# A change to a kernel

A Trainium2 kernel in Tile. Each change is traced through the code before it is run; then its result is given, and at the end why.

## The inputs

From the reference program:

~~~python
kernel_name = 'mk_sandwich_d1_jaxref_r4_e464f4'
def setup_inputs(seed: int=0):
    np.random.seed(seed)
    _w = jnp.asarray
    def _L0_attn_setup():
        import jax, jax.numpy as jnp
        import numpy as np
        EPS = 1e-06
        N_HEADS = 16
        def _stable_softmax(x):
            x_max = jax.lax.stop_gradient(jnp.max(x, axis=-1, keepdims=True))
            exp_x = jnp.exp(jnp.clip(x - x_max, -50.0, 50.0))
            return exp_x / (jnp.sum(exp_x, axis=-1, keepdims=True) + EPS)
        key = jax.random.key(seed)
        k1, k2, k3 = jax.random.split(key, 3)
        B, S, D = (2, 512, 256)
        x = jax.random.normal(k1, (B, S, D), dtype=jnp.float32)
        Wqkv = jax.random.normal(k2, (3 * D, D), dtype=jnp.float32) * 0.02
        Wout = jax.random.normal(k3, (D, D), dtype=jnp.float32) * (0.02 / np.sqrt(2))
        return {'x': x, 'Wqkv': Wqkv, 'Wout': Wout}
    _L0_attn_in = _L0_attn_setup()
    def _L0_ffn_setup():
        import jax, jax.numpy as jnp
        import numpy as np
        D_IN, D_HID = (256, 1024)
        def _ternary(key, shape):
            return jax.random.randint(key, shape, -1, 2).astype(jnp.float32)
        def _tlin(x, w, s):
            return jnp.einsum('bsi,oi->bso', x, w) * s
        key = jax.random.key(seed)
        ks = jax.random.split(key, 12)
        inv = lambda fan: 1.0 / np.sqrt(fan).astype(np.float32)
        return {'x': jax.random.normal(ks[0], (4, 512, D_IN), dtype=jnp.float32), 'w1_w': _ternary(ks[1], (D_HID, D_IN)), 'w1_s': jax.random.uniform(ks[2], (D_HID,), dtype=jnp.float32) * inv(D_IN), 'w2_w': _ternary(ks[3], (D_HID, D_IN)), 'w2_s': jax.random.uniform(ks[4], (D_HID,), dtype=jnp.float32) * inv(D_IN), 'h1_w': _ternary(ks[5], (D_HID, D_HID)), 'h1_s': jax.random.uniform(ks[6], (D_HID,), dtype=jnp.float32) * inv(D_HID), 'h2_w': _ternary(ks[7], (D_HID, D_HID)), 'h2_s': jax.random.uniform(ks[8], (D_HID,), dtype=jnp.float32) * inv(D_HID), 'w3_w': _ternary(ks[9], (D_IN, D_HID)), 'w3_s': jax.random.uniform(ks[10], (D_IN,), dtype=jnp.float32) * inv(D_HID)}
    _L0_ffn_in = _L0_ffn_setup()
    _d = {'L0_attn_x': _L0_attn_in['x'], 'L0_attn_Wqkv': _L0_attn_in['Wqkv'], 'L0_attn_Wout': _L0_attn_in['Wout'], 'L0_ffn_w1_w': _L0_ffn_in['w1_w'], 'L0_ffn_w1_s': _L0_ffn_in['w1_s'], 'L0_ffn_w2_w': _L0_ffn_in['w2_w'], 'L0_ffn_w2_s': _L0_ffn_in['w2_s'], 'L0_ffn_h1_w': _L0_ffn_in['h1_w'], 'L0_ffn_h1_s': _L0_ffn_in['h1_s'], 'L0_ffn_h2_w': _L0_ffn_in['h2_w'], 'L0_ffn_h2_s': _L0_ffn_in['h2_s'], 'L0_ffn_w3_w': _L0_ffn_in['w3_w'], 'L0_ffn_w3_s': _L0_ffn_in['w3_s']}
    _x0 = _d['L0_attn_x']
    _d['L0_attn_x'] = jax.random.normal(jax.random.fold_in(jax.random.key(seed), 1), (4, 1024, 256), dtype=_x0.dtype)
    del _x0
    return _d
~~~

## The kernel

This version passes the check below. Parts that the changes do not touch are left out, as marked.

~~~python
import math
from collections import deque
from contextlib import ExitStack
import concourse.bass as bass
import concourse.tile as tile
from concourse import mybir
from concourse.masks import make_identity
from concourse._compat import with_exitstack
F32 = mybir.dt.float32
F32R = mybir.dt.float32r
BF16 = mybir.dt.bfloat16
I32 = mybir.dt.int32
# ... lines 13 to 16 left out
P = 128
HEADS = 16
DH = 16
SLOT = 32
HPG = P // SLOT
NG = HEADS // HPG
# ... lines 23 to 35 left out
NQ = 512
WIDE = 1024
TPQ = NQ // P
SLOTS = 4
@with_exitstack
def tile_attention_ffn_block(ctx: ExitStack, tc: tile.TileContext, x, wqk, wv, wo, w1, w1s, w2, w2s, h1, h1s, h2, h2s, w3, w3s, out):
    nc = tc.nc
    B, S, D = x.shape
    bad = ctx.enter_context(tc.tile_pool(name="flag", bufs=1)).tile([1, 1], I32, name="bad")
    tile_fast(tc, x, wqk, wv, wo, w1, w1s, w2, w2s, h1, h1s, h2, h2s, w3, w3s, out, bad)
    failed = nc.values_load(bad[0:1, 0:1], min_val=0, max_val=1 << 24)
    with tc.If(failed > 0):
        tile_general(tc, x, wqk, wv, wo, w1, w1s, w2, w2s, h1, h1s, h2, h2s, w3, w3s, out)
class Step:
    def __init__(self, run, gap=0, tensor=True, heavy=False, work=0):
        self.run, self.gap, self.tensor, self.heavy, self.work = run, gap, tensor, heavy, work
        self.ready, self.patient = lambda: True, heavy
class Norms:
    def __init__(self, nc, const, small):
        self.nc, self.small = nc, small
        self.minus_half = const.tile([P, TPQ], F32, name="minus_half")
        nc.vector.memset(self.minus_half, -0.5)
    def gather(self, tiles, i0=0, mv=None):
        nc = self.nc
        if mv is None:
            mv = self.small.tile([P, TPQ, 2], F32, tag="mv", name="mv")
        for i, t in enumerate(tiles):
            st = self.small.tile([P, 6], F32, tag="st", name="st")
            nc.vector.bn_stats(st, t)
            nc.vector.bn_aggr(mv[:, i0 + i, :], st)
        return mv
    def root(self, mv, n=TPQ):
        nc = self.nc
        ve = self.small.tile([P, TPQ], F32, tag="ve", name="ve")
        nc.vector.tensor_scalar(ve[:, :n], mv[:, :n, 1], LN_EPS, None, ALU.add)
        rstd = self.small.tile([P, TPQ], F32, tag="rstd", name="rstd")
        nc.gpsimd.tensor_tensor(rstd[:, :n], ve[:, :n], self.minus_half[:, :n], ALU.pow)
        return mv, rstd
    def stats(self, tiles):
        return self.root(self.gather(tiles), len(tiles))
    def shift(self, stats, n=TPQ):
        mv, rstd = stats
        nb = self.small.tile([P, TPQ], F32, tag="nb", name="nb")
        self.nc.vector.scalar_tensor_tensor(nb[:, :n], mv[:, :n, 0], -1.0, rstd[:, :n], ALU.mult, ALU.mult)
        return rstd, nb
    def scale(self, o, t, shifted, i):
        rstd, nb = shifted
        self.nc.scalar.activation(o, t, AF.Identity, bias=nb[:, i : i + 1], scale=rstd[:, i : i + 1])
    def apply(self, o, t, stats, i):
        mv, rstd = stats
        self.nc.vector.tensor_scalar(o, t, mv[:, i, 0:1], rstd[:, i : i + 1], ALU.subtract, ALU.mult)
@with_exitstack
def tile_fast(ctx: ExitStack, tc: tile.TileContext, x, wqk, wv, wo, w1, w1s, w2, w2s, h1, h1s, h2, h2s, w3, w3s, out, bad):
    nc = tc.nc
    B, S, D = x.shape
    HID = w1.shape[1]
    DC = D // P
    HC = HID // P
    NT = S // P
    NH = S // NQ
    HPT = P // DH
    GPT = HPT // HPG
    const = ctx.enter_context(tc.tile_pool(name="const", bufs=1))
    xpool = ctx.enter_context(tc.tile_pool(name="x", bufs=1))
    small = ctx.enter_context(tc.tile_pool(name="small", bufs=3))
    dram = ctx.enter_context(tc.tile_pool(name="rounded", bufs=1, space=bass.MemoryType.DRAM))
    shuffle = ctx.enter_context(tc.tile_pool(name="shuffle", bufs=2, space=bass.MemoryType.DRAM))
    xs = [xpool.tile([P, NT, D], F32, tag=f"x{b}", name=f"x{b}") for b in range(B)]
    assert EARLY == NH * P
    def pieces(h, view):
        t, n = NH + (TPQ - 1) * h, TPQ * h
        return (slice(n, n + 1), view[:, h : h + 1, :]), (slice(n + 1, n + TPQ), view[:, t : t + TPQ - 1, :])
    def load_x(b, halves=range(NH)):
        view = x[b].rearrange("(t p) d -> p t d", p=P)
# ... lines 110 to 118 left out
    nc.scalar.activation(small.tile([P, 1], F32, tag="warm", name="warm", bufs=1), ones, AF.Exp)
    norms = Norms(nc, const, small)
    weights = {"w1": w1, "w2": w2, "w3": w3, "h1": h1, "h2": h2}
    rows_at_once = {n: WIDE // w.shape[1] for n, w in weights.items()}
    square = ("h1", "h2")
    blocks = [(n, c) for n, w in weights.items() if n not in square for c in range(0, w.shape[0] // P, rows_at_once[n])]
    corners = [(n, c, x) for n in square for c in range(HC // 2) for x in range(2)]
    counts = sum(w.shape[0] * w.shape[1] for w in weights.values()) // (P * WIDE)
    misses = const.tile([P, counts + B * 2], F32, name="misses")
# ... lines 128 to 133 left out
    both = ctx.enter_context(tc.tile_pool(name="both", bufs=1))
    ps = ctx.enter_context(tc.tile_pool(name="ps", bufs=3, space=PSUM))
    ps_acc = ctx.enter_context(tc.tile_pool(name="ps_acc", bufs=1, space=PSUM))
    ps_misc = ctx.enter_context(tc.tile_pool(name="ps_misc", bufs=1, space=PSUM))
    with ExitStack() as actx, ExitStack() as rctx:
# ... lines 139 to 155 left out
        def load_rest():
            def load(out, in_):
                return lambda: nc.sync.dma_start(out=out, in_=in_)
# ... lines 159 to 183 left out
        work = actx.enter_context(tc.tile_pool(name="work", bufs=2, side="right"))
        def misc(name):
            return ps_misc.tile([P, NQ], F32, tag="misc", name=name)
        def round_weights(n, c):
            st = {}
            def rows(w):
                return w[c * P : (c + rows_at_once[n]) * P, :].rearrange("(i p) d -> p i d", p=P)
            def load():
                st["w"] = work.tile([P, WIDE], F32, tag="w", name="w", bufs=1)
                nc.gpsimd.dma_start(out=st["w"].rearrange("p (i d) -> p i d", i=rows_at_once[n]), in_=rows(weights[n]))
            def cast():
                st["r"] = work.tile([P, WIDE], F32R, tag="wr", name="wr", bufs=1)
                nc.gpsimd.tensor_copy(st["r"], st["w"])
                nc.gpsimd.dma_start(out=rows(rounded[n]).bitcast(F32), in_=st["r"].bitcast(F32).rearrange("p (i d) -> p i d", i=rows_at_once[n]))
# ... lines 198 to 202 left out
            def load():
                st["w"] = work.tile([P, WIDE], F32, tag="w", name="w", bufs=1)
                rows = weights[n].rearrange("(j c p) (i x n) -> c x p j i n", j=2, p=P, i=2, x=2)[c, x]
                for j in range(2):
                    nc.gpsimd.dma_start(out=st["w"].rearrange("p (j i n) -> p j i n", j=2, i=2)[:, j], in_=rows[:, j])
            def store(r, k0, k1):
                nc.gpsimd.dma_start(
                    out=factors[n][k0:k1, :, c, x * half : (x + 1) * half].rearrange("k p n -> p k n").bitcast(F32),
                    in_=r.bitcast(F32).rearrange("p (k n) -> p k n", n=half)[:, : k1 - k0],
                )
# ... lines 213 to 231 left out
        def to_scalar(o, i, scale=1.0):
            nc.scalar.activation(o, i, AF.Copy, scale=scale)
        def to_vector(o, i, scale=1.0):
# ... lines 235 to 239 left out
            def gather(h, i):
                def run():
                    st["mv", h] = norms.gather(rows(h)[i : i + 2], i, st.get(("mv", h)))
                return run
            def root(h):
                def run():
                    st["ln", h] = norms.root(st["mv", h])
                return run
            def apply(h, i0):
                def run():
                    if i0 == 0:
                        st["xn"] = work.tile([P, TPQ, D], F32, tag="xn", name="xn", bufs=1)
                    for i in range(i0, i0 + 2):
                        norms.apply(st["xn"][:, i, :], rows(h)[i], st["ln", h], i)
                return run
            def transposes(h, c):
                def run():
                    if h == c == 0:
                        st["xT"] = work.tile([P, DC, S], F32, tag="xT", name=f"xT_{b}", bufs=1)
                    pt = space(f"pt_{b}_{h}_{c}")
                    for i in range(TPQ):
                        nc.tensor.transpose(pt[:, i * P : (i + 1) * P], st["xn"][:, i, c * P : (c + 1) * P], ident)
                    copy(st["xT"][:, c, h * NQ : (h + 1) * NQ], pt)
                return run
            def values(t0):
                def run():
                    pv = space(f"pv_{b}_{t0}").rearrange("p (t d) -> p t d", d=D)
                    for i in range(2):
                        for c in range(DC):
                            by_slots(pv[:, i, :], st["xT"][:, c, (t0 + i) * P : (t0 + i + 1) * P], wv_sb[:, c, :], start=c == 0, stop=c == DC - 1)
                    copy(cv[:, t0 : t0 + 2, :], pv)
# ... lines 271 to 283 left out
                def run():
                    sq = st["sq", w, m] = work.tile([P, NQ], BF16, tag="sq", name="sq", bufs=2)
                    hi = cq[w, m, "hi"][:, h * NQ : (h + 1) * NQ].bitcast(F32)
                    nc.vector.tensor_mul(sq, hi, hi)
# ... lines 288 to 292 left out
                        st["sum"] = work.tile([P, DC], F32, tag="sum", name="sum", bufs=2)
                        st["sum2"] = work.tile([P, DC], BF16, tag="sum2", name="sum2", bufs=2)
                    t = st["sum"][:, m : m + 1]
                    nc.vector.tensor_reduce(t, cq[1, m, "hi"].bitcast(F32), AX.X, ALU.add)
# ... lines 297 to 299 left out
                def run():
                    pn = space(f"pn_{b}_{m}_{h}")
                    for w in range(2):
                        nc.tensor.matmul(pn[SLOT * (2 * m + w) : SLOT * (2 * m + w + 1), :], heads_bf, st["sq", w, m], start=True, stop=True)
                    own = slice(2 * SLOT * m, 2 * SLOT * (m + 1))
                    nc.vector.tensor_reduce(st["norm"][own, TPQ * h : TPQ * (h + 1)], pn[own, :].rearrange("p (t n) -> p t n", n=P), AX.X, ALU.max)
# ... lines 306 to 343 left out
            def copy(u, j, n):
                def run(queue):
                    k = "hi" if (j // 2 == 0 if w == 0 else j % 2 == 0) else "lo"
                    r = (g % GPT) * HPG * DH + (2 * u + n) * DH
                    o = n * ROWS + j * DH
                    queue.dma_start(out=stacks[w, i, u][o : o + DH, c0:c1].bitcast(F32), in_=cq[w, m, k][r : r + DH, c0:c1].bitcast(F32))
                return run
# ... lines 351 to 355 left out
        def stack(b, g):
# ... lines 357 to 360 left out
            steps = few([lambda copy=copy: copy(nc.sync) for w in (1, 0) for copy in copies(g, w)], 4 if g < GPT or later["qk1"] == b else 6)
            steps[0].ready = lambda: g < GPT or later["qk1"] == b
            return steps + [Step(done, 0, False)]
        def slots(b, g, t0=0, t1=NT):
            def run():
                nc.gpsimd.tensor_copy(
                    vaug[g % 2][:, t0:t1, :, 0:DH], cv[:, t0:t1, HPG * DH * g : HPG * DH * (g + 1)].rearrange("p t (h e) -> p t h e", e=DH)
                )
                slotted[g % 2] = b, g, t1
            return run
        stacked, slotted, outstanding = [None] * 2, [None] * 2, []
        tiles = [(b, g, h, c, u) for b in range(B) for g in range(NG) for h in range(NH) for c in range(NT) for u in range(2)]
# ... lines 373 to 423 left out
        def divide_last(g, h, o, top):
            def run():
                both = ps.tile([P, 2, NQ], F32, tag="big", name="po")
# ... lines 427 to 434 left out
            return [Step(run, 1)]
        def ending(b, h, copy):
            st = {}
            def transposes(c):
                def run():
                    if c == 0:
                        st["oT"] = work.tile([P, DC, NQ], F32, tag="oT", name=f"oT_{b}_{h}", bufs=1)
                        st["y"] = (both if h else work).tile([P, TPQ, D], F32, tag="y", name=f"y_{b}_{h}", bufs=1)
# ... lines 443 to 445 left out
                    copy(st["oT"][:, c, :], pt)
                return run
            def project(t0):
                def run():
                    py = misc(f"py_{b}_{h}_{t0}").rearrange("p (t d) -> p t d", d=D)
                    for i in range(2):
                        for c in range(DC):
                            by_slots(py[:, i, :], st["oT"][:, c, (t0 + i) * P : (t0 + i + 1) * P], wo_sb[:, c, :], start=c == 0, stop=c == DC - 1)
                    (copy if b == B - 1 else to_scalar)(st["y"][:, t0 : t0 + 2, :], py)
                return run
            def gather(i):
                def run():
                    st["mv"] = norms.gather([st["y"][:, j, :] for j in range(i, i + 2)], i, st.get("mv"))
                return run
            def root():
# ... lines 461 to 468 stand in the diff
                    xr = xs[b][:, h * TPQ + i : h * TPQ + i + 2, :]
                    nc.vector.tensor_add(xr, xr, st["y"][:, i : i + 2, :])
                return run
            steps = [Step(transposes(c), 1, work=1) for c in range(DC)] + [Step(project(t), 2, heavy=True) for t in range(0, TPQ, 2)]
            tail = (
                [Step(gather(i), 1, False, work=1.6) for i in range(0, TPQ, 2)] + [Step(root, 0, False, work=0.3)]
                + [Step(apply(i), 1, False, work=1.2) for i in range(0, TPQ, 2)] + [Step(residual(i), 1, False, work=1) for i in range(0, TPQ, 2)]
            )
            if b < B - 1:
                return steps + [Step(lambda: side.add(tail), 0, False)]
            return steps + ([Step(open_ffn, 0, False)] if h == NH - 1 else []) + tail
        class Side:
            def __init__(self):
                self.first, self.rest, self.slot = [], [], 0
                self.room = 0.0
                self.tired = False
            def add(self, steps, first=False):
                chain = [list(steps), self.slot]
                (self.first if first else self.rest).append(chain)
                return chain
            def due(self, chain, slot, free):
                step = chain[0][0] if chain[0] else None
                if not step or slot - chain[1] < step.gap or step.tensor and not free:
                    return None
                return step if step.ready() and not (step.patient and self.tired) else None
            def next_tensor(self, slot):
                for steps, at in self.first + self.rest:
                    steps = list(steps)
                    while step := self.due((steps, at), slot, True):
                        if step.tensor:
                            return step
                        at = slot
                        steps.pop(0)
            def next_is_heavy(self):
                step = self.next_tensor(self.slot + 1)
                return step is not None and step.heavy
            def take(self, room=math.inf, spare=0.0):
                self.slot += 1
                free, heavy = True, False
                step = self.next_tensor(self.slot)
                self.room = min(self.room, 0.5) + room - (step.work - step.heavy if step else 0)
                for chain in self.first + self.rest:
                    while (step := self.due(chain, self.slot, free)) and (step.tensor or not step.work or self.room > spare):
# ... lines 512 to 514 left out
                        free = free and not step.tensor
# ... lines 516 to 518 left out
            def flush(self):
                while any(c[0] for c in self.first + self.rest):
                    self.take()
        side = Side()
# ... lines 523 to 528 left out
        def begin(b):
            if b + 1 < B:
# ... lines 531 to 537 left out
                steps = norm[0] + norm[1] + xt[0]
# ... lines 539 to 551 left out
        def unit_end(b, g, h):
# ... lines 553 to 557 left out
            if g == NG - 1:
                last = ending(b, h, to_scalar if (b, h) == (B - 1, NH - 1) else to_vector)
# ... lines 560 to 565 left out
            n, at = g + 2, b
            if n >= NG:
                n, at = n - NG, b + 1
# ... lines 569 to 580 left out
            elif g == NG - 3:
# ... lines 582 to 587 left out
                second[-DC].ready = lambda: not outstanding
                side.add([Step(lambda: None, 3, False)] + prepare(0, to_vector) + second)
            if g == NG - 1:
                begin(b + 1)
        spare = [cq[w, m, k] for m in range(DC) for w in range(2) for k in ("hi", "lo")]
# ... lines 593 to 595 left out
        halves_of = [(b, h) for b in range(B) for h in range(NH)]
        free = deque()
        ffn = {}
        order = (0, 1, 4, 5, 2, 3, 6)
# ... lines 600 to 602 left out
        def load_factor(q):
            if q >= B * 2 * len(order):
                return
            n, k = square[q // len(order) % 2], order[q % len(order)]
            for i, t in enumerate(ring_of[q % SLOTS]):
                nc.sync.dma_start(out=t.bitcast(F32), in_=factors[n][k, :, 2 * i : 2 * i + 2, :].bitcast(F32))
        def open_ffn():
            actx.close()
            fb = ctx.enter_context(tc.tile_pool(name="fb", bufs=1, side="right", reuse_waits="tile"))
            free.extend((fb, f"b{i}") for i in range(14))
            w3_sb = fb.tile([P, HC, D], F32R, name="w3_sb")
# ... lines 614 to 627 stand in the diff
            def rows():
                return [xs[b][:, t, :] for t in range(h * TPQ, (h + 1) * TPQ)]
            def apply(i0):
                def run():
                    if i0 == 0:
                        st["xn"] = both.tile([P, TPQ, D], F32, tag="y", name=f"fxn_{n}", bufs=1)
                        if b:
                            st["to"] = norms.shift(st["ln"])
                    for i in range(i0, i0 + 2):
                        (norms.scale if b else norms.apply)(st["xn"][:, i, :], rows()[i], st["to" if b else "ln"], i)
                return run
            def transposes(c):
                def run():
                    pt = misc(f"fpt_{n}_{c}")
                    for i in range(TPQ):
                        nc.tensor.transpose(pt[:, i * P : (i + 1) * P], st["xn"][:, i, c * P : (c + 1) * P], ident)
                    hi, lo = (t[:, c, :] for t in x_in[h])
# ... lines 645 to 657 stand in the diff
        class Operand:
            def __init__(self, raw, drop=()):
                self.raw, self.hi, self.lo, self.drop = raw, [None] * 2, [None] * 2, drop
            def high(self, i):
                self.hi[i] = Half("hi", F32R)
                nc.scalar.copy(self.hi[i].t, self.raw[i].t)
            def low(self, i):
                self.lo[i] = Half("lo", F32R)
                nc.vector.tensor_sub(self.lo[i].t, self.raw[i].t, self.hi[i].t.bitcast(F32))
                if self.drop:
                    self.raw[i].release()
            def pairs(self, c):
                return [half[c // 2].t[:, c % 2, :] for half in (self.hi, self.lo)]
            def release(self):
                for half in self.hi + self.lo:
                    half.release()
        def subtract(o, a, b):
            nc.vector.tensor_sub(o.t, a.t, b.t)
        def gated(x, steps):
            for h in range(NH):
                for m in range(HC):
                    i, c = m // (HC // 2), m % (HC // 2)
                    if c % 2 == 0:
                        x.setdefault((i, h), []).append(Half("g"))
# ... lines 682 to 693 left out
        class Layer:
            def __init__(self, x, corner, low):
                self.x = x
                self.b11, self.b21, self.b22, self.b12 = (x[at] for at in ((0, 0), (1, 0), (1, 1), (0, 1)))
                self.t2 = []
                self.moving = [corner, low] + [Operand(raw, True) for raw in (self.t2, self.b12, self.b21, self.b11, self.b22)]
                self.moving[2].drop = False
                self.out = {}
            def t1(self, i):
                return lambda: subtract(self.b11[i], self.b12[i], self.b11[i])
            def make2(self, i):
                def run():
                    self.t2.append(Half("t2"))
                    subtract(self.t2[i], self.b22[i], self.b11[i])
                return run
            def make4(self, i):
                def run():
                    subtract(self.b21[i], self.b21[i], self.t2[i])
                    self.t2[i].release()
                return run
            def make3(self, i):
                return lambda: subtract(self.b12[i], self.b22[i], self.b12[i])
            def high(self, k, i):
                return lambda: self.moving[k].high(i)
            def low(self, k, i):
# ... lines 719 to 738 stand in the diff
                        m = HC // 2 * i + 2 * r + j
                        nc.scalar.activation(o.t[:, j, :], (o.t if src is None else src)[:, j, :], AF.Gelu, scale=scale[:, m : m + 1])
                def space(r):
                    at[r] = ps.tile([P, 2, NQ], F32, tag="big", name="ph")
                    return at[r]
                def products(k, r, start):
                    p = at[r]
                    for c in range(HC // 2):
                        for j in range(2):
                            w = ring_of[(q + k) % SLOTS][c // 2][:, c % 2, (2 * r + j) * P : (2 * r + j + 1) * P]
                            for n, half in enumerate(self.moving[k].pairs(c)):
                                nc.tensor.matmul(
                                    p[:, j, :], w, half,
                                    start=start and c == n == 0, stop=c == HC // 2 - 1 and n == 1, skip_group_check=True,
                                )
                    if r:
                        self.moving[k].release()
                        load_factor(q + k + SLOTS)
                def add(n, i, j, r):
                    o = out[n][r]
                    out.setdefault((i, j), []).append(o)
                    nc.vector.tensor_add(o.t, at[r], o.t)
                    gelu(o, i, r)
                def keep_copy(n, r):
                    o = Half(n)
                    out.setdefault(n, []).append(o)
# ... lines 765 to 769 left out
                def branch(r):
                    first[r] = at[r]
                    nc.scalar.copy(space(r), first[r])
                first = {}
                def second(r):
                    p, at[r] = at[r], first[r]
                    products(1, r, False)
                    at[r] = p
                    straight(0, r, first[r])
                def after(g):
                    emit(steps.get(g, ()))
                    emit(extra.get(g, ()))
                space(0), products(0, 0, True), branch(0), after(0)
                space(1), products(0, 1, True), after(1)
                second(0), branch(1), after(2)
                products(2, 0, False), keep_copy("u", 0), after(3)
                second(1), after(4)
                products(2, 1, False), keep_copy("u", 1), after(5)
                for g in range(6, 14):
                    k, r = g // 2, g % 2
                    if k == 5:
                        space(r)
                    products(k, r, k == 5)
                    if k == 3:
                        keep_copy("w", r)
                    elif k == 4:
                        straight(1, r, at[r])
                    else:
# ... lines 798 to 842 stand in the diff
                    emit(after.get(2 * h + t0 // 2, ()))
                    if b == B - 1:
                        ln = norms.stats([z[:, t, :] for t in range(t0, t0 + 2)])
                        for j, t in enumerate(range(t0, t0 + 2)):
                            norms.apply(z[:, t, :], z[:, t, :], ln, j)
                            nc.vector.tensor_add(z[:, t, :], z[:, t, :], xs[b][:, h * TPQ + t, :])
                            for at, tokens in pieces(h, view):
# ... lines 850 to 883 stand in the diff
                st["total"] = small.tile([P, 1], F32, tag="total", name="total")
                nc.vector.tensor_reduce(st["total"], misses, AX.X, ALU.add)
            def run():
                pn = misc("pn")
                nc.tensor.matmul(pn[0:1, 0:1], st["total"], ones, start=True, stop=True)
                nc.vector.tensor_copy(bad, pn[0:1, 0:1])
            return [Step(add, 0, False), Step(run, 4)]
# ... lines 891 to 903 stand in the diff
                for at in ((0, 0), (1, 0), (0, 1), (1, 1)):
# ... lines 905 to 947 stand in the diff
            return ps.tile([P, 2, NQ], F32, tag="big", name=name)[:, 0, :] if alone else misc(name)
        def first_copy(*args):
            (to_scalar if alone else to_vector)(*args)
        norm, xt, qk, v, flags = prologue(0, first_space, first_copy)
        queues = [nc.scalar] + [nc.gpsimd, nc.sync] * 3 + [nc.gpsimd]
        idle = misc("idle")
        for _ in range(WARM):
            nc.tensor.matmul(idle, zeros[:, 0:P], zeros, start=True, stop=True)
        normalise = [steps[: TPQ // 2] for steps in xt]
        for step in norm[0] + normalise[0] + norm[1]:
            step.run()
        for h in range(NH):
            for step in xt[h][TPQ // 2 :]:
                step.run()
            for w, step in zip((1, 0), qk[0][h]):
                if (h, w) == (0, 0):
                    compact(0)
                step.run()
                for i, copy in enumerate(copies(0, w, h * NQ, (h + 1) * NQ)):
                    copy(queues[i % len(queues)])
                if w and h + 1 < NH:
                    for step in normalise[h + 1]:
                        step.run()
# ... lines 971 to 978 left out
        side.add([s for k in blocks for s in round_weights(*k)] + [s for k in corners for s in round_corners(*k)])
        made = seen = weighed = 0
        def make(end):
            nonlocal made
            for k in range(made, min(end, weighed + RING, len(tiles))):
                exponentials(k)
                made = k + 1
# ... lines 986 to 1020 left out
def tile_general(ctx: ExitStack, tc: tile.TileContext, x, wqk, wv, wo, w1, w1s, w2, w2s, h1, h1s, h2, h2s, w3, w3s, out):
    nc = tc.nc
    B, S, D = x.shape
    HID = w1.shape[1]
    DC = D // P
    HC = HID // P
    NT = S // P
    NH = S // NQ
    const = ctx.enter_context(tc.tile_pool(name="gconst", bufs=1))
    small = ctx.enter_context(tc.tile_pool(name="gsmall", bufs=3))
    work = ctx.enter_context(tc.tile_pool(name="gwork", bufs=2))
    one = ctx.enter_context(tc.tile_pool(name="gone", bufs=1))
    ps = ctx.enter_context(tc.tile_pool(name="gps", bufs=2, space=PSUM))
# ... lines 1034 to 1037 left out
    norms = Norms(nc, const, small)
    extra = ident.rearrange("p (i j) -> p i j", j=SLOT)[:, :, DH]
# ... lines 1040 to 1071 left out
        st = norms.stats(src)
# ... lines 1073 to 1081 left out
        st = norms.stats([y[:, i, :] for i in range(TPQ)])
# ... lines 1083 to 1189 left out
def kernel(**inputs):
# ... lines 1191 to 1194 left out
    B, S, D = a["attn_x"].shape
# ... lines 1196 to 1220 left out
~~~

## The check

Each version is built for the chip and then run in the instruction-level simulator with its race detector on. The run must end, and the outputs must be finite and agree with the reference within bounds. A version can fail by a data race, a semaphore race, a deadlock, NaN or inf, wrong values, a read of memory that it has not written, or a refusal by the build. The simulator fills memory that was never written with NaN and refuses most reads of bytes that still belong to an earlier tile. Tile gives a tile its slot at its first write; tiles of one tag take their slots in the order in which the code first writes them, while other ready work may be reordered; a deadlock over slots is found when the kernel is built.

## Change 1, to the kernel above

~~~diff
--- before.py
+++ after.py
@@ -461,8 +461,13 @@
                 st["ln"] = norms.root(st["mv"])
             def apply(i0):
                 def run():
+                    if b == B - 1 and i0 == 0:
+                        st["to"] = norms.shift(st["ln"])
                     for i in range(i0, i0 + 2):
-                        norms.apply(st["y"][:, i, :], st["y"][:, i, :], st["ln"], i)
+                        if b == B - 1:
+                            norms.scale(st["y"][:, i, :], st["y"][:, i, :], st["to"], i)
+                        else:
+                            norms.apply(st["y"][:, i, :], st["y"][:, i, :], st["ln"], i)
                 return run
             def residual(i):
                 def run():
@@ -614,14 +619,14 @@
             homes["w3"] = [w3_sb[:, c, :] for c in range(HC)]
             load_weights("w3")
             ffn["fb"] = fb
-        def norm_steps(tiles, st, gap=1):
+        def norm_steps(tiles, st):
             def gather(i):
                 def run():
                     st["mv"] = norms.gather(tiles()[i : i + 2], i, st.get("mv"))
                 return run
             def root():
                 st["ln"] = norms.root(st["mv"])
-            return [Step(gather(i), gap, False) for i in range(0, TPQ, 2)] + [Step(root, 0, False)]
+            return [Step(gather(i), 1, False) for i in range(0, TPQ, 2)] + [Step(root, 0, False)]
         def prepare(n, copy):
             st = {}
             b, h = halves_of[n]
@@ -645,13 +650,11 @@
                     copy(hi, pt)
                     nc.vector.tensor_sub(lo, pt, hi.bitcast(F32))
                 return run
-            return (
-                norm_steps(rows, st) + [Step(apply(i), 0 if b and i else 1, False) for i in range(0, TPQ, 2)]
-                + [Step(transposes(c), 1 if c or b else 2) for c in range(DC)]
-            )
+            return norm_steps(rows, st) + [Step(apply(i), 1, False) for i in range(0, TPQ, 2)] + [Step(transposes(c), 1 if c else 2) for c in range(DC)]
         class Half:
             def __init__(self, name, dtype=F32):
                 self.at = free.popleft()
+                print("FREE", name, len(free))
                 self.t = self.at[0].tile([P, 2, NQ], dtype, tag=self.at[1], name=name, bufs=1)
             def release(self):
                 free.append(self.at)
@@ -719,20 +722,18 @@
                 return lambda: self.moving[k].low(i)
             def run(self, q, scale, extra):
                 out, at = self.out, {}
-                take = [side.take]
                 hi, lo = self.high, self.low
                 steps = {
                     0: [hi(2, 0), self.t1(1), self.make2(1), lo(2, 0)],
                     1: [hi(2, 1), lo(2, 1), self.make4(0), self.make4(1)],
                     2: [self.make3(0), self.make3(1), hi(3, 0), lo(3, 0)],
-                    3: [hi(3, 1), lo(3, 1)] + take,
-                    4: [hi(4, 0)] + take + [lo(4, 0)],
-                    5: [hi(4, 1)] + take + [lo(4, 1)],
-                    6: [hi(5, 0)] + take + [lo(5, 0)],
-                    7: [hi(5, 1)] + take + [lo(5, 1)],
-                    8: [hi(6, 0)] + take + [lo(6, 0)],
-                    9: [hi(6, 1)] + take + [lo(6, 1)],
-                    10: take, 11: take,
+                    3: [hi(3, 1), lo(3, 1)],
+                    4: [hi(4, 0), lo(4, 0)],
+                    5: [hi(4, 1), lo(4, 1)],
+                    6: [hi(5, 0), lo(5, 0)],
+                    7: [hi(5, 1), lo(5, 1)],
+                    8: [hi(6, 0), lo(6, 0)],
+                    9: [hi(6, 1), lo(6, 1)],
                 }
                 def gelu(o, i, r, src=None):
                     for j in range(2):
@@ -798,45 +799,43 @@
                         add(*(("w", 1, 1) if k == 5 else ("u", 0, 1)), r)
                     after(g)
                 return {n: out[n] for n in ((0, 0), (1, 0), (1, 1), (0, 1))}
-        def tail(b, h, z, gap):
-            st = {}
-            n = h * TPQ
+        class Tail:
+            def __init__(self, b, h, z):
+                self.b, self.n, self.h, self.z, self.mv = b, h * TPQ, h, z, None
+            def gather(self, i):
+                self.mv = norms.gather([self.z[:, t, :] for t in range(i, i + 2)], i, self.mv)
+            def root(self):
+                self.ln = norms.root(self.mv)
+            def apply(self, i0):
+                if i0 == 0:
+                    self.to = norms.shift(self.ln)
+                for t in range(i0, i0 + 2):
+                    norms.scale(self.z[:, t, :], self.z[:, t, :], self.to, t)
+            def add(self, t):
+                nc.vector.tensor_add(self.z[:, t : t + 2, :], self.z[:, t : t + 2, :], xs[self.b][:, self.n + t : self.n + t + 2, :])
+            def store(self):
+                for at, tokens in pieces(self.h, out[self.b].rearrange("(t p) d -> p t d", p=P)):
+                    nc.sync.dma_start(out=tokens, in_=self.z[:, at.start - self.n : at.stop - self.n, :])
+        def finish(b, x, after):
             view = out[b].rearrange("(t p) d -> p t d", p=P)
-            def apply(i0):
-                def run():
-                    if i0 == 0:
-                        st["to"] = norms.shift(st["ln"])
-                    for t in range(i0, i0 + 2):
-                        norms.scale(z[:, t, :], z[:, t, :], st["to"], t)
-                return run
-            def add(t):
-                def run():
-                    nc.vector.tensor_add(z[:, t : t + 2, :], z[:, t : t + 2, :], xs[b][:, n + t : n + t + 2, :])
-                return run
-            def store():
-                for at, tokens in pieces(h, view):
-                    nc.sync.dma_start(out=tokens, in_=z[:, at.start - n : at.stop - n, :])
-            return (
-                norm_steps(lambda: [z[:, t, :] for t in range(TPQ)], st, gap)
-                + [Step(apply(i), 0 if i else gap, False) for i in range(0, TPQ, 2)] + [Step(add(t), gap, False) for t in range(0, TPQ, 2)] + [Step(store, 0, False)]
-            )
-        def finish(b, x, after, then):
-            view = out[b].rearrange("(t p) d -> p t d", p=P)
+            tails = []
             for h in range(NH):
                 if h:
-                    block, z = None, both.tile([P, TPQ, D], F32, tag="y", name="z", bufs=1)
+                    z = both.tile([P, TPQ, D], F32, tag="y", name="z", bufs=1)
                 else:
                     block = Half("z")
                     z = block.t.rearrange("p c (t d) -> p (c t) d", d=D)
+                tails.append(Tail(b, h, z))
+                order = [c for i in ((1, 0) if h else (0, 1)) for c in range(i * HC // 2, (i + 1) * HC // 2)]
                 for t0 in range(0, TPQ, 2):
                     p = ps.tile([P, 2, NQ], F32, tag="big", name="pz")
-                    for c in range(HC):
+                    for c in order:
                         i, d = c // (HC // 2), c % (HC // 2)
                         for j in range(2):
                             for n, half in enumerate(x[i, h].pairs(d)):
                                 nc.tensor.matmul(
                                     p[:, j, :D], half[:, (t0 + j) * P : (t0 + j + 1) * P], homes["w3"][c],
-                                    start=c == n == 0, stop=c == HC - 1 and n == 1,
+                                    start=c == order[0] and n == 0, stop=c == order[-1] and n == 1,
                                 )
                     ts = slice(t0, t0 + 2)
                     nc.vector.tensor_mul(z[:, ts, :], p[:, :, :D], w3s_sb.unsqueeze(1).to_broadcast([P, 2, D]))
@@ -850,34 +849,46 @@
                                 k = h * TPQ + t - at.start
                                 if 0 <= k < at.stop - at.start:
                                     nc.sync.dma_start(out=tokens[:, k, :], in_=z[:, t, :])
+                        continue
+                    tails[h].gather(t0)
+                    if t0:
+                        tails[h].root()
+                    elif h:
+                        tails[0].apply(0)
+                        tails[0].apply(2)
                 for i in range(2):
                     x[i, h].release()
-                if b < B - 1 and not h:
-                    chain = side.add(tail(b, h, z, 2) + [Step(block.release, 0, False)], True)
-                elif b < B - 1:
-                    chain[0].extend([Step(lambda: None, 0, False)] + tail(b, h, z, 1) + then)
-                    return chain
-        def check_weights():
-            parts = []
-            for n, w in weights.items():
-                i = rows_at_once[n]
-                for c in range(0, w.shape[0] // P, i):
-                    parts.append(count(len(parts), w[c * P : (c + i) * P, :].rearrange("(i p) d -> p i d", p=P), i))
-            return parts
-        def count(k, rows, i):
-            st = {}
-            def load():
-                st["w"] = xs[0][:, TPQ * (k % 2) : TPQ * (k % 2 + 1), :].rearrange("p t d -> p (t d)")
-                nc.sync.dma_start(out=st["w"].rearrange("p (i d) -> p i d", i=i), in_=rows)
-            def cast():
-                st["i"] = ffn["fb"].tile([P, WIDE], mybir.dt.int8, tag="whole", name="whole", bufs=2)
-                nc.scalar.copy(st["i"], st["w"])
-            def run():
-                nc.vector.scalar_tensor_tensor(st["w"], st["w"], 1.0, st["i"], ALU.mult, ALU.not_equal, accum_out=misses[:, k : k + 1])
-            steps = [Step(load, 1, False), Step(cast, 2, False), Step(run, 2, False)]
-            for step in steps[1:]:
-                step.ready = lambda: quiet[0]
-            return steps
+            if b == B - 1:
+                return {}
+            one, two = tails
+            return {
+                0: [lambda: one.add(0)], 1: [lambda: one.add(2), one.store, block.release], 2: [lambda: two.apply(0)], 3: [lambda: two.apply(2)],
+                4: [lambda: two.add(0)], 5: [lambda: two.add(2), two.store],
+            }
+        class Checks:
+            def __init__(self):
+                self.blocks = [(w, c, rows_at_once[n]) for n, w in weights.items() for c in range(0, w.shape[0] // P, rows_at_once[n])]
+                self.loaded = self.made = self.seen = 0
+                self.st = {}
+            def load(self):
+                k = self.loaded
+                if k < min(len(self.blocks), self.seen + 2):
+                    w, c, i = self.blocks[k]
+                    self.st[k] = xs[0][:, TPQ * (k % 2) : TPQ * (k % 2 + 1), :].rearrange("p t d -> p (t d)")
+                    nc.sync.dma_start(out=self.st[k].rearrange("p (i d) -> p i d", i=i), in_=w[c * P : (c + i) * P, :].rearrange("(i p) d -> p i d", p=P))
+                    self.loaded += 1
+            def cast(self):
+                k = self.made
+                if k < self.loaded:
+                    self.st["i", k] = ffn["fb"].tile([P, WIDE], mybir.dt.int8, tag="whole", name="whole", bufs=2)
+                    nc.scalar.copy(self.st["i", k], self.st[k])
+                    self.made += 1
+            def run(self):
+                k = self.seen
+                if k < self.made:
+                    nc.vector.scalar_tensor_tensor(self.st[k], self.st[k], 1.0, self.st["i", k], ALU.mult, ALU.not_equal, accum_out=misses[:, k : k + 1])
+                    self.seen += 1
+                    self.load()
         def judge():
             st = {}
             def add():
@@ -891,13 +902,28 @@
         def until(done):
             while not done():
                 side.take()
-        quiet = [False]
         def feed_forward():
             chain = ends[B - 1, NH - 1]
-            checks = check_weights()
-            def check():
-                for k in range(2):
-                    side.add(sum(checks[k::2], []))
+            checks = Checks()
+            tails = {}
+            def split(o, i):
+                return [lambda: o.high(i), lambda: o.low(i)]
+            def ending(layer, drop):
+                for at in ((0, 0), (1, 0), (1, 1), (0, 1)):
+                    layer.out[at] = []
+                ops = {at: Operand(layer.out[at], drop) for at in ((0, 0), (1, 0), (1, 1), (0, 1))}
+                extra = {g: [] for g in range(14)}
+                for g, at, i in ((7, (0, 0), 0), (10, (0, 0), 1), (11, (1, 0), 0), (12, (1, 0), 1)):
+                    extra[g] += split(ops[at], i)
+                return ops, extra
+            def prepared(extra, steps):
+                for g, k in zip((3, 4, 4, 5, 6, 8, 9), range(7)):
+                    extra[g].insert(0, steps[k].run)
+            def checked(steps, casts, runs):
+                for g in casts:
+                    steps[g].append(checks.cast)
+                for g in runs:
+                    steps[g].insert(0, checks.run)
             for b in range(B):
                 last = b == B - 1
                 x = {}
@@ -905,43 +931,50 @@
                     x[at] = []
                 corner, low = Operand(x[0, 0]), Operand(x[1, 0])
                 one = Layer(x, corner, low)
-                opened = [lambda: until(lambda: "fb" in ffn)] if b == 0 else []
-                def split(o, i):
-                    return [lambda: o.high(i), lambda: o.low(i)]
-                steps = {g: [side.take] for g in range(NH * HC)}
+                steps = {g: [] for g in range(NH * HC)}
+                if b == 0:
+                    for g in steps:
+                        steps[g].append(side.take)
+                    steps[7].append(lambda: until(lambda: "fb" in ffn))
+                for g, runs in tails.items():
+                    steps[g] += runs
                 for g, runs in (
-                    (7, opened + split(corner, 0)), (8, split(corner, 1)), (10, split(low, 0)), (11, split(low, 1)),
-                    (12, [one.t1(0)]), (13, [one.make2(0)]), (14, []), (15, []),
+                    (7 if b == 0 else 6, split(corner, 0)), (8 if b == 0 else 7, split(corner, 1)), (9, split(low, 0)), (11, split(low, 1)),
+                    (12, [one.t1(0)]), (14, [one.make2(0)]),
                 ):
                     steps[g] += runs
+                if b == 1:
+                    steps[6] += [checks.load, checks.load]
+                if b:
+                    checked(steps, (1, 6, 11), (3, 8, 13))
                 gated(x, steps)
                 until(lambda: made_factors[0] == len(corners) and "fb" in ffn)
-                if b + 1 < B:
-                    chain[0].extend(prepare(2 * b + 2, to_scalar) + prepare(2 * b + 3, to_scalar))
                 q = 2 * 7 * b
-                quiet[0] = True
-                ends_of = {}
-                def ending(layer, drop):
-                    for at in ((0, 0), (1, 0), (1, 1), (0, 1)):
-                        layer.out[at] = []
-                    ops = {at: Operand(layer.out[at], drop) for at in ((0, 0), (1, 0), (1, 1), (0, 1))}
-                    return ops, {
-                        8: split(ops[0, 0], 0), 9: split(ops[0, 0], 1), 10: split(ops[1, 0], 0), 11: split(ops[1, 0], 1),
-                    }
                 ops, extra = ending(one, False)
+                if b == 0:
+                    for g in range(3, 12):
+                        extra[g].append(side.take)
+                if b:
+                    checked(extra, (3, 4, 10), (5, 6, 12))
+                if not last:
+                    prepared(extra, prepare(2 * b + 2, to_scalar))
                 y = one.run(q, scales["h1"], extra)
+                until(lambda: not chain[0])
                 two = Layer(y, ops[0, 0], ops[1, 0])
                 ops, extra = ending(two, True)
-                extra[12] = split(ops[1, 1], 0) + split(ops[1, 1], 1)
+                if b:
+                    checked(extra, (3, 4), (5, 6))
+                if not last:
+                    prepared(extra, prepare(2 * b + 3, to_scalar))
+                else:
+                    for g, step in zip((8, 9), judge()):
+                        extra[g].append(step.run)
+                extra[12] += split(ops[1, 1], 0)
+                extra[13] += split(ops[1, 1], 1) + split(ops[0, 1], 0)
                 emit([two.t1(0), two.make2(0)])
                 two.run(q + 7, scales["h2"], extra)
-                until(lambda: not chain[0])
-                quiet[0] = False
-                if last:
-                    side.flush()
-                    side.add(judge())
-                    side.flush()
-                chain = finish(b, ops, {0: split(ops[0, 1], 0) + split(ops[0, 1], 1)}, [Step(check, 0, False)] if b == 0 else [])
+                tails = finish(b, ops, {0: split(ops[0, 1], 1)})
+            assert checks.seen == len(checks.blocks)
             side.flush()
         alone = True
         def first_space(name):
~~~

### Trace

1. Hunks in order.
- `ending`: for b == B-1, `apply` moves from VectorE `norms.apply` to `norms.shift` plus ScalarE `norms.scale`, in place on `st["y"]`. It touches small tag `nb`.
- `norm_steps` loses `gap`. `prepare` gaps change.
- `Half` gains a `print`.
- `Layer.run`: `side.take` entries leave groups 3 to 11.
- `tail` becomes class `Tail`. `finish` runs gather and root inline, returns a dict of later work and takes `order` for the w3 accumulation.
- `check_weights`/`count` become `Checks`, touching `xs[0]`, tag `whole` and `misses`.
- `feed_forward`: new `prepared` and `checked`; `split` and a changed `ending` move out of the loop over `b`. Splits move between groups, and prepare steps are called directly at fixed groups.

2. The `ending` hunk: is `st["to"]` set before use? `apply(0)` sets it and `apply(2)` reuses it, and the tail list puts `root` before both. `nb` is written whole for n=4. An ACTIVATE with per-partition scale and bias is `func(scale * in + bias)`, as the Trainium skill's ScalarE page states, so rstd·y − mean·rstd matches the subtract-multiply. Legal and equal.

3. `Half`: `print` emits no instruction. Could the moved splits empty `free`? Its full size is in lines left out, so the old and new peaks are compared for layer one, assuming `straight` takes one half per call (its body is left out). At the start there are 8 raw + 8 corner/low + 1 t2 = 17.
- After g2: 18. At g3, u makes 19, then hi and lo reach 21 before the raw release leaves 20.
- g4: low releases 4, straight adds 1, step 4 nets +1: 18. g5: 16. g6: 18.
- g7: −4, w +1, step +1 = 16; the new split of (0,0)[0] makes 18.
- g8: straight 19, hi/lo peak 21, then 20. g9: 18. g10: the split makes 20. g11: 18. g12: 20. g13: 16.
- The old schedule had splits at 8, 9, 10, 11: g8 20, g9 20, g10 22.

The new peak of 21 is under the old 22, so `free.popleft()` is not worsened here.

4. Do the split sources exist at their groups? `second(0)` and `second(1)` call `straight(0, …)` by groups 2 and 4, ahead of 7 and 10. `straight(1, …)` runs at g8 and g9, ahead of 11 and 12. `add("w", 1, 1)` at g10 and g11 precedes extra 12 and 13. `add("u", 0, 1)` at g12 precedes `split(ops[0, 1], 0)` at 13. For index 1, `after = {0: split(ops[0, 1], 1)}` runs during h=0 of `finish`, and h=1 reads it later. Closed by `setdefault(...).append` into the same lists that `ending` created.

5. `finish` accumulation: for h=0, order is 0..7; for h=1 it is 4..7, 0..3. `start=c == order[0] and n == 0` is true for the first matmul of each j, and `stop` is at `order[-1]`. With j inside c, both j outputs take `start`. Do they clear each other? `p` is [P, 2, 512] fp32, 4 KiB, so j=0 and j=1 are different 2 KiB banks. The PSUM page clears only the bank written, so both sums survive.

6. `Checks`: the counts. w1, w2 and w3 give 2 blocks each, h1 and h2 give 8 each: 22. Each of b=1,2,3 offers casts at gated 1, 6, 11, layer one 3, 4, 10 and layer two 3, 4: 8. At b=1, the cast at 1 finds nothing, since loads come at 6. That leaves 7+8+8 = 23 useful chances, and runs at 3 likewise find nothing: 23. Both reach 22, so `assert checks.seen == len(checks.blocks)` can hold. `xs[0]` is overwritten from gated 6 of b=1, after `two.add(2)` at 5, the last read of batch 0's residual. `judge` at groups 8 and 9 of the last layer follows runs at 5 and 6. All 22 `misses` columns are written by then.

7. The dict of tails: `one.store` and `block.release` share entry 1, `two.store` is entry 5. The tag `y` of `both`: z of h=1 is last used at gated 5, and the next `fxn` is written in layer one, group 5. No crossing in code order.

8. `prepared`: `for g, k in zip((3, 4, 4, 5, 6, 8, 9), range(7)): extra[g].insert(0, steps[k].run)`. With TPQ=4 and DC=2, `prepare` returns seven steps: 0 gather(0), 1 gather(2), 2 root, 3 apply(0), 4 apply(2), 5 and 6 the transposes. By hand:
- k=0: extra[3] starts with gather(0).
- k=1: extra[4] starts with gather(2).
- k=2: g is again 4, and `insert(0, …)` puts root in front of gather(2).

So extra[4] for b=0 reads [root, gather(2), side.take]. Does anything restore the order? `after(4)` does `emit(extra.get(g, ()))`; `emit` is left out, but lists such as `[lambda: o.high(i), lambda: o.low(i)]` and `[hi(2, 0), self.t1(1), …]` need front-to-back calls. The Step gaps play no part, since `.run` is called directly.

9. What does root read then? gather(0) creates `mv` as a fresh `small` tile [P, 4, 2] and `bn_aggr` writes `mv[:, 0, :]` and `mv[:, 1, :]` only. root calls `norms.root(st["mv"])` with n=TPQ=4, whose `tensor_scalar(ve[:, :n], mv[:, :n, 1], …)` reads entries 0 to 3. Entries 2 and 3 have no writer in this tile before that. gather(2) fills them afterwards through `st.get("mv")`, and Tile then makes those writes wait for the read. Dependency tracking follows code order and cannot move the read later.

10. What do those bytes hold? Tag `mv` has three slots and many earlier tiles: every half of an attention batch gathered four entries, and `ending` did so too. The slot was therefore fully written by an earlier `mv`, and entries 2 and 3 still belong to it. The simulator refuses such a read, before any wrong rstd for tokens 2 and 3 could reach `norms.scale`. It is met first in layer one of b=0, group 4, on every schedule, and recurs at each later `prepared`.

11. Other places, briefly. At b>0, `checked` inserts before `prepared` in layer one and two, so nothing there separates root from gather(2) correctly either. x_in[0] and x_in[1] are refilled after `gated` of the same b in code order.

12. Weighing. Slots, splits, PSUM starts and check counts close on printed lines. The certain fault is the reversed pair in extra[4]: root reads two `mv` entries not yet written in that tile. It should show as a refused read of another tile's bytes. Were stale bytes let through, wrong values would follow; NaN needs a virgin slot, unlikely after attention. The forecast is a failure by reading unwritten or stale memory.

Verdict before the run: it reads memory that it has not written, or goes out of bounds (chance of passing: 4 in 100).

### Result

The version read memory that it had not written, or went out of bounds.

~~~text
RuntimeError: Attempt to read data for sbuf tensor mv_7188 (id: 532) accessed memory that's potentially conflicting with
  - mv_6427 (line 61, id: 449)
~~~

## Trying a fix

Steps 8 to 10 found this fault: `mv_7188` is the tile that `root` reads, and `mv_6427`, the one to which the message gives line 61, is the earlier tile in its slot. The repair must put `gather(2)` ahead of `root` within `extra[4]`.

~~~diff
--- before.py
+++ after.py
@@ -918,5 +918,5 @@
                 return ops, extra
             def prepared(extra, steps):
-                for g, k in zip((3, 4, 4, 5, 6, 8, 9), range(7)):
+                for g, k in reversed(list(zip((3, 4, 4, 5, 6, 8, 9), range(7)))):
                     extra[g].insert(0, steps[k].run)
             def checked(steps, casts, runs):
~~~

Inserted from last to first, the two steps of group 4 come out as gather(2), then root, so all four `mv` entries are written before the read. No tile or instruction is added. Remaining risks were hidden by the early stop: `fxn` takes tag `y` at group 5 and must follow the attention tail, which eight takes after the opening should finish, and the pool of halves must suffice. Both look sound, so passing is likely. Chance of passing: 85 in 100.

The patched version passed the check.

The pass confirms that gather(2) before root removes the refused read; the patched version was not run on a chip. The try was wrong that the early stop had hidden the halves and tag `y`. An empty `free` stops `popleft()` while the kernel is being built, and a deadlock over slots is found then too. Change 1 had already been built when the simulator refused the read, so its build had settled both, and the patched version's build agrees. The patch cures the fault and adds no wait beyond the one the data needs. It gives up nothing of the change: the steps keep their groups, and the same line serves both calls of `prepared` for a batch. No run tested another hunk alone.

## Why change 1 failed

The deciding rule comes from the code and the message: an entry of a fresh tile needs its writer before its reader in code order, whatever an earlier tile left in the slot. In the kernel before the change, the steps of `prepare` went to a `side` chain, popped from the front, so both gathers preceded the root. A chip would be harmed too (not run): `rstd` for tiles 2 and 3 would come from stale variances.

The trace in hindsight. The trace's forecast was right, by the right cause. Step 8 decided it, by carrying out the two insertions into `extra[4]`; steps 9 and 10 followed the read to the older tile's bytes. Step 6's "All 22 `misses` columns" covers only the block counts: the tile has `counts + B * 2` = 30 columns, and the writers of the other 8 are not printed. Step 8's reading that `emit` goes front to back agrees with both runs, and the message settles step 10's question of whose bytes are read. Step 3 rested on a guess that `straight` takes one half, and step 4 on its left-out body; both builds bear out that the halves suffice, but not each count. Step 12 was therefore wrong that slots and splits close on printed lines. Step 10's "tokens 2 and 3" should read token tiles 2 and 3, since each entry of `mv` serves one tile of 128 tokens. Step 10 leaned partly on attention code that is left out.

To carry over. When steps of an ordered chain are scattered into lists with `insert(0, …)`, write out every list that receives two of them and check that the writer of each tile entry still precedes its reader.
